# A change to a kernel

A Trainium2 kernel in raw Bass. Each change is traced through the code before it is run; then its result is given, and at the end why.

## The inputs

From the reference program:

~~~python
kernel_name = 'mk_xattn_seq_d2_seqx_r2_98df86'
~~~

The reference program's inputs, by name, type and shape:

~~~text
x: float32 [16, 256, 512]
ctx_1024: float32 [16, 256, 512]
mask_BxSxS2_bk0: bool [16, 256, 256]
L0_xattn_qn_w: float32 [512]
L0_xattn_qn_b: float32 [512]
L0_xattn_cn_w: float32 [512]
L0_xattn_cn_b: float32 [512]
L0_xattn_n2_w: float32 [512]
L0_xattn_n2_b: float32 [512]
L0_xattn_q_w: float32 [512, 512]
L0_xattn_kv_w: float32 [512, 1024]
L0_xattn_proj_w: float32 [512, 512]
L0_xattn_proj_b: float32 [512]
L0_xattn_fc1_w: float32 [512, 2048]
L0_xattn_fc1_b: float32 [2048]
L0_xattn_fc2_w: float32 [2048, 512]
L0_xattn_fc2_b: float32 [512]
L1_xattn_Wq1: float32 [16, 512, 32]
L1_xattn_Wk1: float32 [16, 512, 32]
L1_xattn_Wv1: float32 [16, 512, 32]
L1_xattn_Wq2: float32 [16, 512, 32]
L1_xattn_Wk2: float32 [16, 512, 32]
L1_xattn_Wv2: float32 [16, 512, 32]
L1_xattn_ln1_g: float32 [512]
L1_xattn_ln1_b: float32 [512]
L1_xattn_ln2_g: float32 [512]
L1_xattn_ln2_b: float32 [512]
L1_xattn_ln3_g: float32 [512]
L1_xattn_ln3_b: float32 [512]
L1_xattn_fc1_w: float32 [512, 512]
L1_xattn_fc1_b: float32 [512]
L1_xattn_fc2_w: float32 [512, 512]
L1_xattn_fc2_b: float32 [512]
~~~

## The kernel

This version passes the check below. Parts that the changes do not touch are left out, as marked.

~~~python
from contextlib import ExitStack
import numpy as np
import concourse.bass as bass
from concourse import mybir
F32 = mybir.dt.float32
F32R = mybir.dt.float32r
BF16 = mybir.dt.bfloat16
I32 = mybir.dt.int32
U8 = mybir.dt.uint8
ALU = mybir.AluOpType
ACT = mybir.ActivationFunctionType
AX_X = mybir.AxisListType.X
P = 128
B, S, C = 16, 256, 512
H = 16
DH = C // H
KC = C // P
HC = P // DH
TT = S // P
HID = 4 * C
EPS = 1e-5
SCALE = float(DH) ** -0.5
# ... lines 23 to 25 left out
UNITS = KC * TT * 2
IT = 16
class Chain:
    def __init__(self, eng, sem, head, per):
        self.eng, self.sem, self.head, self.per = eng, sem, head, per
        self.base, self.k, self.entered = 0, 0, False
    def turn(self, b):
# ... lines 33 to 35 left out
        self.base, self.k = self.head + b * self.per, 0
# ... lines 37 to 39 left out
    def wait(self):
        self.eng.wait_ge(self.sem, self.base + self.k)
    def hold(self, s):
        hold(self.eng, self.sem, self.base + self.k, s)
# ... lines 44 to 50 left out
class Signals(dict):
# ... lines 52 to 57 left out
    def close(self):
        self.nc.clear_and_free_semaphores(list(self.values()))
        self.nc.all_engine_barrier()
PASSES = ((0, 0), (0, 1), (1, 0))
def product(pe, out, lhs, rhs):
    last = None
    n = 0
    for k in range(KC):
        for a, c in PASSES:
            last = pe.matmul(out, lhs(k, a), rhs(k, c), start=(n == 0), stop=(n == KC * len(PASSES) - 1))
            n += 1
    return last
def attention_phase(nc, kind, x_src, ctx_src, mask_src, dst, mats, vecs, keep):
    masked_ctx, causal, cross = kind == "mask", kind == "causal", kind == "cross"
    lengths = not masked_ctx
    two = not causal
    NP = 4 if two else 2
    NM = len(mats)
    with ExitStack() as ctx:
        def sb(name, shape, dt=F32):
            return ctx.enter_context(nc.sbuf_tensor(f"{kind}_{name}", shape, dt))
        def bank(name, dt=F32):
            return ctx.enter_context(nc.psum_tensor(f"{kind}_{name}", [P, 512], dt))
        W = [sb(f"w_{part}", [P, NM, KC, C], F32R) for part in ("hi", "lo")]
# ... lines 82 to 86 left out
        xT = [sb(f"xT_{part}", [P, KC, S], F32R) for part in ("hi", "lo")]
        if two:
            c_in = sb("c_in", [P, TT, C])
            cT = [sb(f"cT_{part}", [P, KC, S], F32R) for part in ("hi", "lo")]
        else:
# ... lines 92 to 100 stand in the diff
            m_in = sb("m_in", [P, TT, S], U8)
            mask = sb("mask", [P, TT, S])
            wcol = sb("wcol", [P, 4, KC])
            wq_scale = sb("wq_scale", [P, KC])
            bias_rep = sb("bias_rep", [P, KC, P])
            qk_bias = sb("qk_bias", [P, 2, KC])
# ... lines 107 to 111 left out
            half = sb("half", [P, 4])
            zT = [sb(f"zT_{part}", [P, KC, S], F32R) for part in ("hi", "lo")]
        else:
# ... lines 115 to 121 stand in the diff
            rlen = sb("rlen", [P, HC])
            nan0 = sb("nan0", [P, 2, HC])
            cut = sb("cut", [P, 2, HC, 3 * P if causal else S], BF16)
# ... lines 125 to 133 left out
        if cross:
            x2T = [sb(f"x2T_{part}", [P, KC, S], F32R) for part in ("hi", "lo")]
            h32 = sb("h32", [P, KC, S])
            hT = [sb(f"hT_{part}", [P, KC, S], F32R) for part in ("hi", "lo")]
# ... lines 138 to 141 left out
            m0 = sb("m0", [P, TT])
        SC = [bank(f"scores{i}") for i in range(3)]
        PT = [bank(f"probsT{i}") for i in range(2)]
# ... lines 145 to 150 stand in the diff
        def where_vecs():
            if masked_ctx:
                return [(wcol[:, i, :], (v)) for i, v in enumerate(vecs[0:4])] + [
# ... lines 154 to 162 left out
        def _(sp):
            for to, frm in where_vecs():
                sp.dma_start(to, frm).then_inc(s["vec_loaded"], IT)
            def load_inputs(b, first=False):
                if not first:
                    hold(sp, s["t_ps"], NP * b, s)
                    if lengths:
                        hold(sp, s["x_seen"], b, s)
                sp.dma_start(x_in[:], tokens(x_src, b)).then_inc(s["x_loaded"], IT)
                if two:
                    sp.dma_start(c_in[:], tokens(ctx_src, b)).then_inc(s["c_loaded"], IT)
                if masked_ctx:
                    if not first:
# ... lines 176 to 178 left out
            load_inputs(0, first=True)
            for i, m in enumerate(mats):
                if i >= 2:
                    sp.wait_ge(s["w_hi_done"], i - 1)
                    sp.wait_ge(s["w_lo_done"], i - 1)
                    if masked_ctx and i - 2 < 3:
                        sp.wait_ge(s["bias_ps"], i - 1)
                sp.dma_start(stage[:, i % 2], rows(m)).then_inc(s[f"stage_loaded{i % 2}"], IT)
            def turn(b, last=False):
                sp.dma_start(res[:], tokens(x_src, b)).then_inc(s["res_loaded"], IT)
                if not last:
# ... lines 190 to 195 left out
            turn(B - 1, last=True)
        @block.gpsimd
        def _(pool):
            pool.memset(ident[:], 0.0).then_inc(s["pool_chain"], 1)
            pool.wait_ge(s["pool_chain"], 1)
            pool.affine_select(out=ident[:], in_=ident[:], compare_op=ALU.not_equal, fill=1.0, base=0,
# ... lines 202 to 207 stand in the diff
                          ).then_inc(s["pool_chain"], 1)
                pool.wait_ge(s["pool_chain"], 4)
                pool.tensor_copy(key[:], iota_i[:]).then_inc(s["pool_chain"], 1)
                pool.wait_ge(s["pool_chain"], 5)
                pool.affine_select(out=key[:, 0:P], in_=key[:, 0:P], compare_op=ALU.is_ge, fill=BEYOND, base=0,
                                   pattern=[[-1, P]], channel_multiplier=1).then_inc(s["pool_setup"], 1)
                pool.affine_select(out=key[:, P:3 * P], in_=key[:, P:3 * P], compare_op=ALU.is_ge, fill=BEYOND,
                                   base=P, pattern=[[-1, S]], channel_multiplier=1).then_inc(s["pool_setup"], 1)
                n = 5
            elif cross:
                pool.iota(iota_i[:], pattern=[[1, S]], base=0, channel_multiplier=0).then_inc(s["pool_chain"], 1)
                pool.wait_ge(s["pool_chain"], 3)
                pool.tensor_copy(key[:], iota_i[:]).then_inc(s["pool_setup"], 1)
                n = 3
            pool.wait_ge(s["pool_chain"], n)
            def front(b):
                if masked_ctx:
# ... lines 225 to 227 left out
                    for i in range(4):
                        t = (x_in if i < 2 else c_in)[:, i % 2]
                        pool.tensor_scalar(t, t, mv[:, i, 0:1], rstd[:, i:i + 1], ALU.subtract, ALU.mult
                                           ).then_inc(s["x_ready"], 1)
                if cross:
                    pool.wait_ge(s["c_loaded"], IT * (b + 1))
                    hold(pool, s["x_seen"], b + 1, s)
                    for t in range(TT):
                        pool.tensor_scalar(c_in[:, t], c_in[:, t], m_next[:, t:t + 1], None, ALU.mult
                                           ).then_inc(s["c_masked"], 1)
            def turn(b, last=False):
                if not last:
                    front(b + 1)
                if masked_ctx:
                    pool.wait_ge(s["res_loaded"], IT * (b + 1))
                    for t in range(TT):
                        pool.tensor_tensor(res[:, t], res[:, t], p_bias[:], ALU.add).then_inc(s["res_biased"], 1)
                if causal or cross:
# ... lines 246 to 249 left out
            if masked_ctx:
# ... lines 251 to 254 left out
            turn(B - 1, last=True)
        @block.scalar
        def _(act):
            act.wait_ge(s["vec_loaded"], IT * NV)
            if masked_ctx:
                act.wait_ge(s["setup"], 1)
            for i in range(NM):
                act.wait_ge(s[f"stage_loaded{i % 2}"], IT * (i // 2 + 1))
                st = stage[:, i % 2]
                for k in range(KC):
                    if masked_ctx and i < 3:
                        sc = wq_scale[:, k:k + 1] if i == 0 else wcol[:, 2, k:k + 1]
                        ins = act.activation(W[0][:, i, k], st[:, k], ACT.Identity, scale=sc)
                    else:
                        ins = act.activation(W[0][:, i, k], st[:, k], ACT.Copy, scale=-SCALE if i == 0 else 1.0)
                ins.then_inc(s["w_hi_done"], 1)
# ... lines 271 to 291 stand in the diff
                    for t in range(TT):
                        act.wait_ge(s["v_ps"], TT * b + t + 1)
                        if not first:
                            act.wait_ge(s["av_done"], UNITS * b)
                        act.activation(V[:, t, :, 0:DH], SC[1 + t][:].rearrange("p (h d) -> p h d", h=H), ACT.Copy
                                       ).then_inc(s["v_ready"], 1)
            def width(u):
                return P if causal and (u // 2) % 2 == 0 else S
            def exps(b, u):
                act.wait_ge(s["masked"], UNITS * b + u + 1)
                w = width(u)
                for j in range(2):
                    ins = act.activation(prob[:, u % 3, j, 0:w], SC[u % 3][:, j * w:(j + 1) * w], ACT.Exp,
                                         bias=low[:, u % 3, j:j + 1], scale=-1.0)
                ins.then_inc(s["exp_done"], 1)
# ... lines 307 to 335 stand in the diff
                        act.activation(x2T[0][:, 2 * p:2 * p + 2, :],
                                       SC[p][:].rearrange("p (c t) -> p c t", c=2), ACT.Copy
                                       ).then_inc(s["post_hi"], 1)
                    for p in range(2):
                        act.wait_ge(s["f1_ps"], 2 * b + p + 1)
                        for i in range(2):
                            m = 2 * p + i
                            ins = act.activation(h32[:, m, :], SC[2 - p][:, i * S:(i + 1) * S], ACT.Relu,
                                                 bias=f1b[:, m:m + 1])
                        ins.then_inc(s["f1_act"], 1)
            for k in range(NP):
                turned(0, k)
# ... lines 348 to 355 stand in the diff
        @block.vector
        def _(dve):
            head = {"mask": 2, "causal": 5, "cross": 5}[kind]
            per = {"mask": 6, "causal": 27, "cross": 33}[kind]
            chain = Chain(dve, s["chain"], head, per)
            dve.wait_ge(s["vec_loaded"], IT * NV)
            if masked_ctx:
                dve.tensor_scalar(wq_scale[:], wcol[:, 0, :], -SCALE, None, ALU.mult).then_inc(s["setup"], 1)
            else:
                dve.sem_inc(s["setup"], 1)
            for part in range(2):
                dve.memset(K[part][:].bitcast(F32), 0.0)
            if masked_ctx:
                dve.memset(bias_rep[:], 1.0)
# ... lines 370 to 376 stand in the diff
                for k in range(KC):
                    ins = dve.tensor_scalar(bias_rep[:, k, :], bias_rep[:, k, :], wcol[:, 3, k:k + 1], None, ALU.mult)
                ins.then_inc(s["setup"], 1)
            for i in range(NM):
# ... lines 381 to 383 left out
                for k in range(KC):
                    if masked_ctx and i < 3:
# ... lines 386 to 388 left out
                    ins = dve.scalar_tensor_tensor(out=W[1][:, i, k], in0=st[:, k], scalar=sc, in1=hi[:, k],
                                                   op0=ALU.mult, op1=ALU.subtract)
                ins.then_inc(s["w_lo_done"], 1)
                if masked_ctx and i < 3:
                    dve.wait_ge(s["bias_ps"], i + 1)
                    if i == 0:
                        dve.tensor_scalar(qk_bias[:, 0, :], G[:, 0:KC], -SCALE, None, ALU.mult
                                          ).then_inc(s["bias_done"], 1)
                    elif i == 1:
                        dve.tensor_copy(qk_bias[:, 1, :], G[:, 0:KC]).then_inc(s["bias_done"], 1)
                    else:
                        dve.tensor_copy(v_bias[:], O[:]).then_inc(s["bias_done"], 1)
            def front(b):
                if masked_ctx:
# ... lines 403 to 412 left out
                    dve.tensor_scalar(rstd[:], mv[:, :, 1], EPS, None, ALU.add).then_inc(s["var_ready"], 1)
# ... lines 414 to 416 left out
                    chain.wait()
                    dve.tensor_scalar(m_next[:], big[:], 0.0, None, ALU.not_equal).then_inc(s["x_seen"], 1)
            def turned(b, k):
# ... lines 420 to 451 stand in the diff
                                  ).then_inc(s["flags_done"], 1)
            def cuts(b, c):
                r = c % 2
                dve.wait_ge(s["len_ps"], KC * b + c + 1)
                dve.tensor_copy(lens[:], M[:, 16:16 + HC]).then_inc(s["len_read"], 1)
                dve.wait_ge(s["len_read"], KC * b + c + 1)
                chain.done(dve.reciprocal(rlen[:], lens[:]))
                chain.wait()
                dve.tensor_scalar(nan0[:, r, :], rlen[:], 0.0, None, ALU.mult)
                for j in range(HC):
                    ins = dve.tensor_scalar(cut[:, r, j, :], key[:], lens[:, j:j + 1], BIG, ALU.is_ge, ALU.mult)
                chain.done(ins)
                chain.wait()
            def values(b, first=False):
                if masked_ctx:
                    for t in range(TT):
                        dve.wait_ge(s["v_ps"], TT * b + t + 1)
                        if not first:
                            dve.wait_ge(s["av_done"], UNITS * b)
                        dve.tensor_tensor(V[:, t, :, 0:DH], SC[1 + t][:].rearrange("p (h d) -> p h d", h=H),
                                          v_bias[:].rearrange("p (h d) -> p h d", h=H), ALU.add
                                          ).then_inc(s["v_ready"], 1)
            def mask_floats(b):
                dve.wait_ge(s["m_loaded"], IT * (b + 1))
                dve.tensor_scalar(mask[:], m_in[:], F32_MAX, None, ALU.mult).then_inc(s["m_ready"], 1)
            def masks_and_minima(b, u):
                c, qt, pr = u // 4, (u // 2) % 2, u % 2
                if masked_ctx and u == 0:
                    dve.wait_ge(s["m_ready"], b + 1)
                hold(dve, s["s_ready"], UNITS * b + u + 1, s)
                for j in range(2):
                    if masked_ctx:
                        w, extra = S, mask[:, qt, :]
                    elif causal:
                        w = P if qt == 0 else S
                        extra = cut[:, c % 2, 2 * pr + j, (P if qt else 0):(3 * P if qt else P)]
                    else:
                        w, extra = S, cut[:, c % 2, 2 * pr + j, :]
                    sc = SC[u % 3][:, j * w:(j + 1) * w]
# ... lines 491 to 500 stand in the diff
                chain.wait()
                if lengths:
                    for t in range(TT):
                        ins = dve.tensor_tensor(rs[:, t, :], rs[:, t, :], nan0[:, c % 2, :], ALU.add)
                    chain.done(ins)
                    chain.wait()
                    for t in range(TT):
                        ins = dve.tensor_scalar(rs[:, t, :], rs[:, t, :], m_cur[:, t:t + 1], None, ALU.mult)
                    chain.done(ins)
                    chain.wait()
                dve.tensor_tensor(z[:, :, c * P:(c + 1) * P].rearrange("p t (h d) -> p t h d", h=HC),
                                  Ov[:, :, :, 0:DH], rs[:].unsqueeze(3).to_broadcast([P, TT, HC, DH]), ALU.mult
                                  ).then_inc(s["z_done"], 1)
            def layer_norm(gain, shift, b, n, i):
# ... lines 515 to 522 left out
                dve.tensor_scalar(rstd[:], mv[:, :, 1], EPS, None, ALU.add).then_inc(s["lnvar"], 1)
                for t in range(TT):
                    ins = dve.scalar_tensor_tensor(out=res[:, t], in0=res[:, t], scalar=mv[:, t, 0:1], in1=gain[:],
                                                   op0=ALU.subtract, op1=ALU.mult)
# ... lines 527 to 529 left out
                for t in range(TT):
                    ins = dve.scalar_tensor_tensor(out=res[:, t], in0=res[:, t], scalar=rstd[:, t:t + 1],
                                                   in1=shift[:], op0=ALU.mult, op1=ALU.add)
                return ins
            def post(b):
                if masked_ctx:
                    for p in range(2):
                        dve.wait_ge(s["post_hi"], 2 * b + p + 1)
                        dve.tensor_tensor(zT[1][:, 2 * p:2 * p + 2, :], SC[p][:].rearrange("p (c t) -> p c t", c=2),
                                          zT[0][:, 2 * p:2 * p + 2, :].bitcast(F32), ALU.subtract
                                          ).then_inc(s["post_lo"], 1)
                else:
                    dve.wait_ge(s["res_loaded"], IT * (b + 1))
                    dve.wait_ge(s["z_done"], KC * (b + 1) + 1)
                    for t in range(TT):
                        ins = dve.tensor_tensor(res[:, t], res[:, t], z[:, t], ALU.add)
# ... lines 546 to 548 left out
                    if causal:
# ... lines 550 to 552 left out
            def project(b):
                for t in range(TT):
# ... lines 555 to 557 left out
                    ins = dve.tensor_tensor(res[:, t], PT[t][:], res[:, t], ALU.add)
                ins.then_inc(s["out_ready"], 1)
            def feed_forward(b):
                for p in range(2):
                    dve.wait_ge(s["post_hi"], 2 * b + p + 1)
                    dve.tensor_tensor(x2T[1][:, 2 * p:2 * p + 2, :], SC[p][:].rearrange("p (c t) -> p c t", c=2),
                                      x2T[0][:, 2 * p:2 * p + 2, :].bitcast(F32), ALU.subtract
                                      ).then_inc(s["post_lo"], 1)
                for p in range(2):
                    sl = slice(2 * p, 2 * p + 2)
                    dve.wait_ge(s["f1_act"], 2 * b + p + 1)
                    dve.tensor_copy(hT[0][:, sl, :], h32[:, sl, :]).then_inc(s["f1_hi"], 1)
                    dve.wait_ge(s["f1_hi"], 2 * b + p + 1)
                    dve.tensor_tensor(hT[1][:, sl, :], h32[:, sl, :], hT[0][:, sl, :].bitcast(F32), ALU.subtract
                                      ).then_inc(s["f1_lo"], 1)
                for t in range(TT):
                    dve.wait_ge(s["proj_ps"], TT * b + t + 1)
                    chain.done(dve.tensor_tensor(z[:, t], PT[t][:], f2b[:], ALU.add))
                chain.wait()
                for t in range(TT):
                    ins = dve.scalar_tensor_tensor(out=res[:, t], in0=z[:, t], scalar=m0[:, t:t + 1], in1=res[:, t],
                                                   op0=ALU.mult, op1=ALU.add)
# ... lines 580 to 582 left out
            def rows_kept(b, nb):
                chain.done(dve.tensor_copy(m_cur[:], m_next[:]))
                if causal:
                    chain.done(dve.tensor_copy(keep[:, bass.ds(nb * TT, TT)], m_next[:]))
                if cross:
                    chain.done(dve.tensor_copy(m0[:], keep[:, bass.ds(nb * TT, TT)]))
# ... lines 589 to 621 stand in the diff
                    feed_forward(b)
                if lengths and not last:
                    rows_kept(b, b + 1)
            dve.sem_inc(s["z_done"], 1)
# ... lines 626 to 637 stand in the diff
            with dve.Fori(0, B - 1) as b:
                turn(b)
            turn(B - 1, last=True)
        @block.tensor
        def _(pe):
            pe.wait_ge(s["pool_setup"], 1)
            if masked_ctx:
                pe.wait_ge(s["vec_loaded"], IT * NV)
                pe.wait_ge(s["setup"], 3)
                for i in range(3):
                    pe.wait_ge(s[f"stage_loaded{i % 2}"], IT * (i // 2 + 1))
                    if i < 2:
                        if i:
                            pe.wait_ge(s["bias_done"], i)
                        for m in range(KC):
                            for k in range(KC):
                                ins = pe.matmul(G[:, m:m + 1], stage[:, i % 2, k, m * P:(m + 1) * P],
# ... lines 655 to 661 left out
            def turn_over(b, k, first=False):
                src = x_in if k < 2 else c_in
                if k % 2 == 0:
                    if masked_ctx:
                        pe.wait_ge(s["x_ready"], 4 * b + k + 2)
                    elif k == 0:
# ... lines 668 to 681 stand in the diff
                for t in range(TT):
                    yield_value(b, t)
            def yield_value(b, t):
                if t == 0:
# ... lines 686 to 693 stand in the diff
                pe.wait_ge(s["e0_in"], KC * b + c + 1)
                for kt in range(TT):
                    ins = pe.matmul(M[:, kt * HC:(kt + 1) * HC], K32[:, kt * P:(kt + 1) * P], Q0[:],
                                    start=True, stop=True)
                ins.then_inc(s["e0_ps"], 1)
            def count(b, c):
                pe.wait_ge(s["flags_done"], KC * b + c + 1)
                for kt in range(TT):
                    ins = pe.matmul(M[:, 16:16 + HC], ones[:], flags[:, kt, :], start=(kt == 0), stop=(kt == TT - 1))
                ins.then_inc(s["len_ps"], 1)
            def scores(b, u):
                c, qt, pr = u // 4, (u // 2) % 2, u % 2
                w = P if causal and qt == 0 else S
                if u % 4 == 0:
                    pe.wait_ge(s["qk_lo"], KC * b + c + 1)
# ... lines 709 to 713 left out
                for a, k in PASSES:
                    ins = pe.matmul(SC[u % 3][:, 0:2 * w].rearrange("p (h k) -> p h k", h=2),
                                    Q[a][:, c % 2, qt * P:(qt + 1) * P], K[k][:, c % 2, 2 * pr:2 * pr + 2, 0:w],
                                    start=(n == 0), stop=(n == 2))
                    n += 1
                ins.then_inc(s["s_ready"], 1)
# ... lines 720 to 725 stand in the diff
                        ins = pe.transpose(PT[u % 2][:, n * P:(n + 1) * P], prob[:, u % 3, j, kt * P:(kt + 1) * P],
                                           ident[:])
                        n += 1
                ins.then_inc(s["pt_ready"], 1)
# ... lines 730 to 779 stand in the diff
                            pe.wait_ge(s["v_ready"], TT * (b + 2) - 1)
                        for i in range(2):
# ... lines 782 to 787 left out
                if masked_ctx:
                    for t in range(TT):
                        product(pe, PT[t][:], lambda k, a: zT[a][:, k, t * P:(t + 1) * P],
                                lambda k, p: W[p][:, 3, k, :]).then_inc(s["proj_ps"], 1)
                if cross:
                    for p in range(2):
                        if p == 0 and not last:
# ... lines 795 to 801 left out
                    for t in range(TT):
                        product(pe, PT[t][:], lambda k, a: hT[a][:, k, t * P:(t + 1) * P],
                                lambda k, p: W[p][:, 4, k, :]).then_inc(s["proj_ps"], 1)
            for k in range(NP):
                turn_over(0, k, first=True)
# ... lines 807 to 814 stand in the diff
                count(0, 0)
            with pe.Fori(0, B - 1) as b:
                turn(b)
            turn(B - 1, last=True)
def mlp_phase(nc, x_src, dst, w1, w2, n_w, n_b, b1, b2):
# ... lines 820 to 825 left out
    with ExitStack() as ctx:
        def sb(name, shape, dt=F32):
            return ctx.enter_context(nc.sbuf_tensor(f"mlp_{name}", shape, dt))
        def bank(name):
            return ctx.enter_context(nc.psum_tensor(f"mlp_{name}", [P, 512], F32))
        W1 = [sb(f"w1_{part}", [P, KC, HID], F32R) for part in ("hi", "lo")]
        W2 = [sb(f"w2_{part}", [P, MH, C], F32R) for part in ("hi", "lo")]
        x = sb("x", [P, NT, C])
        xn = sb("xn", [P, NT, C])
        xT = [sb(f"xT_{part}", [P, KC, N], F32R) for part in ("hi", "lo")]
        h32 = sb("h32", [P, 2, N])
        hT = [sb(f"hT_{part}", [P, 2, N], F32R) for part in ("hi", "lo")]
# ... lines 838 to 849 left out
        TB = [bank(f"turned{i}") for i in range(2)]
# ... lines 851 to 859 left out
        def _(sp):
            for to, frm in ((ncol[:, 0, :], (n_w)), (ncol[:, 1, :], (n_b)), (b1col[:], (b1)),
                            (b2r[:], b2.partition_broadcast(P))):
                sp.dma_start(to, frm).then_inc(s["vec_loaded"], IT)
# ... lines 864 to 870 left out
            def turn(b, last=False):
                if not last:
# ... lines 873 to 881 left out
            turn(TURNS - 1, last=True)
        @block.gpsimd
        def _(pool):
# ... lines 885 to 887 left out
            pool.affine_select(out=ident[:], in_=ident[:], compare_op=ALU.not_equal, fill=1.0, base=0,
                               pattern=[[-1, P]], channel_multiplier=1).then_inc(s["pool_setup"], 1)
# ... lines 890 to 892 left out
            def residual(b, first=False):
                if not first:
                    pool.wait_ge(s["stored"], IT * b)
                for t in range(NT):
                    pool.tensor_tensor(y[:, t], x[:, t], b2r[:], ALU.add).then_inc(s["x_biased"], 1)
# ... lines 898 to 900 left out
            residual(0, first=True)
# ... lines 902 to 905 left out
        def _(act):
            act.wait_ge(s["vec_loaded"], 4 * IT)
            for i in range(8):
                act.wait_ge(s[f"stage_loaded{i % 2}"], IT * (i // 2 + 1))
                for k in range(4):
                    src = stages[i % 2][:, k, :]
                    dst_w = part_of(0, i)[:, k, :]
                    if i < 4:
                        ins = act.activation(dst_w, src, ACT.Identity, scale=ncol[:, 0, k:k + 1])
                    else:
                        ins = act.activation(dst_w, src, ACT.Copy)
                ins.then_inc(s["w_hi"], 1)
            def turned(b, k):
                act.wait_ge(s["t_ps"], KC * b + k + 1)
                act.activation(xT[0][:, k, :], TB[k % 2][:], ACT.Copy).then_inc(s["t_hi"], 1)
            def gelu(b, m):
                act.wait_ge(s["f1_ps"], MH * b + m + 1)
                act.activation(h32[:, m % 2, :], F1[m % 2][:], ACT.Gelu, bias=hb[:, m:m + 1]).then_inc(s["gelu"], 1)
            for k in range(KC):
                turned(0, k)
            act.wait_ge(s["bias_done"], 1)
            with act.Fori(0, TURNS - 1) as b:
                for m in range(MH):
                    gelu(b, m)
                for k in range(KC):
                    turned(b + 1, k)
# ... lines 932 to 934 left out
        def _(dve):
            dve.sem_inc(s["acc_read"], 1)
            def norm(b):
# ... lines 938 to 946 left out
                dve.tensor_scalar(rstd[:], mv[:, :, 1], EPS, None, ALU.add).then_inc(s["var_ready"], 1)
            def apply(b):
                dve.wait_ge(s["rstd_ready"], b + 1)
                for t in range(NT):
                    dve.tensor_scalar(xn[:, t], x[:, t], mv[:, t, 0:1], rstd[:, t:t + 1], ALU.subtract, ALU.mult
                                      ).then_inc(s["xn_ready"], 1)
            def turned(b, k):
                dve.wait_ge(s["t_hi"], KC * b + k + 1)
                dve.tensor_tensor(xT[1][:, k, :], TB[k % 2][:], xT[0][:, k, :].bitcast(F32), ALU.subtract
                                  ).then_inc(s["t_lo"], 1)
            def split(b, m):
# ... lines 958 to 961 left out
                dve.tensor_tensor(hT[1][:, r, :], h32[:, r, :], hT[0][:, r, :].bitcast(F32), ALU.subtract
                                  ).then_inc(s["h_lo"], 1)
            def finish(b):
                dve.wait_ge(s["x_biased"], NT * (b + 1))
                for t in range(NT):
                    dve.wait_ge(s["acc_ready"], NT * b + t + 1)
                    ins = dve.tensor_tensor(y[:, t], ACC[t][:], y[:, t], ALU.add)
# ... lines 969 to 972 left out
            for i in range(8):
                dve.wait_ge(s["w_hi"], i + 1)
                for k in range(4):
                    src = stages[i % 2][:, k, :]
                    hi = part_of(0, i)[:, k, :].bitcast(F32)
                    if i < 4:
                        ins = dve.scalar_tensor_tensor(out=part_of(1, i)[:, k, :], in0=src, scalar=ncol[:, 0, k:k + 1],
                                                       in1=hi, op0=ALU.mult, op1=ALU.subtract)
                    else:
                        ins = dve.tensor_tensor(part_of(1, i)[:, k, :], src, hi, ALU.subtract)
                ins.then_inc(s["w_lo"], 1)
            dve.wait_ge(s["bias_ps"], 4)
            dve.tensor_tensor(hb[:], F1[0][:, 0:MH], b1col[:], ALU.add).then_inc(s["bias_done"], 1)
            dve.wait_ge(s["w_lo"], 8)
            apply(0)
            for k in range(KC):
                turned(0, k)
            with dve.Fori(0, TURNS - 1) as b:
# ... lines 991 to 996 left out
                for k in range(KC):
                    turned(b + 1, k)
# ... lines 999 to 1003 left out
        def _(pe):
# ... lines 1005 to 1013 left out
            pe.wait_ge(s["pool_setup"], 1)
            def turn_over(b, k, first=False):
                if k == 0:
                    pe.wait_ge(s["xn_ready"], NT * (b + 1))
                if k >= 2:
                    pe.wait_ge(s["t_lo"], KC * b + k - 1)
                for t in range(NT):
                    ins = pe.transpose(TB[k % 2][:, t * P:(t + 1) * P], xn[:, t, k * P:(k + 1) * P], ident[:])
                ins.then_inc(s["t_ps"], 1)
# ... lines 1023 to 1037 left out
            def turn(b, last=False):
# ... lines 1039 to 1045 left out
                if not last:
                    pe.wait_ge(s["t_lo"], KC * (b + 2))
# ... lines 1048 to 1052 left out
            pe.wait_ge(s["t_lo"], KC)
# ... lines 1054 to 1103 left out
~~~

## The check

Each version is built for the chip and then run in the instruction-level simulator with its race detector on. The run must end, and the outputs must be finite and agree with the reference within bounds. A version can fail by a data race, a semaphore race, a deadlock, NaN or inf, wrong values, a read of memory that it has not written, or a refusal by the build. The simulator fills memory that was never written with NaN and refuses most reads of bytes that still belong to an earlier tile.

## Change 1, to the kernel above

~~~diff
--- before.py
+++ after.py
@@ -92,9 +92,10 @@
             cT = xT
         Q = [sb(f"q_{part}", [P, 2, S], F32R) for part in ("hi", "lo")]
         K = [sb(f"k_{part}", [P, 2, HC, S], F32R) for part in ("hi", "lo")]
+        K32 = sb("k32", [P, S])
         V = sb("v", [P, TT, H, DH + 1])
         prob = sb("prob", [P, 3, 2, S])
-        probT = sb("probT", [P, 2, 512])
+        probT = sb("probT", [P, 3, 512])
         low = sb("low", [P, 3, 2])
         rs = sb("rs", [P, TT, HC])
         if masked_ctx:
@@ -115,7 +116,7 @@
             ones = sb("ones", [P, P], BF16)
             iota_i = sb("iota_i", [P, 3 * P if causal else S], I32)
             key = sb("key", [P, 3 * P if causal else S], BF16)
-            K32 = sb("k32", [P, S])
+            head_of = sb("head_of", [P, HC])
             Q0 = sb("q0", [P, HC])
             flags = sb("flags", [P, TT, HC], BF16)
             lens = sb("lens", [P, HC])
@@ -145,6 +146,7 @@
         O = bank("attended")
         G = bank("qk")
         M = bank("small")
+        TB = [G, M]
         Ov = O[:, 0:TT * HC * (DH + 1)].rearrange("p (t h d) -> p t h d", t=TT, h=HC)
         s = Signals(nc, kind)
         ctx.callback(s.close)
@@ -202,6 +204,14 @@
                                pattern=[[-1, P]], channel_multiplier=1).then_inc(s["pool_setup"], 1)
             pool.memset(half[:], -0.5).then_inc(s["pool_chain"], 1)
             n = 2
+            if lengths:
+                pool.memset(head_of[:], 1.0).then_inc(s["head_chain"], 1)
+                pool.wait_ge(s["head_chain"], 1)
+                pool.affine_select(out=head_of[:], in_=head_of[:], compare_op=ALU.is_ge, fill=0.0, base=0,
+                                   pattern=[[-DH, HC]], channel_multiplier=1).then_inc(s["head_chain"], 1)
+                pool.wait_ge(s["head_chain"], 2)
+                pool.affine_select(out=head_of[:], in_=head_of[:], compare_op=ALU.is_ge, fill=0.0, base=DH - 1,
+                                   pattern=[[DH, HC]], channel_multiplier=-1).then_inc(s["pool_setup"], 1)
             if causal:
                 pool.iota(iota_i[:, 0:P], pattern=[[1, P]], base=0, channel_multiplier=0).then_inc(s["pool_chain"], 1)
                 pool.iota(iota_i[:, P:3 * P], pattern=[[1, S]], base=0, channel_multiplier=0
@@ -271,21 +281,16 @@
             def turned(b, k):
                 act.wait_ge(s["t_ps"], NP * b + k + 1)
                 to = (xT if k < 2 else cT)[0][:, 2 * (k % 2):2 * (k % 2) + 2, :]
-                act.activation(to, M[:].rearrange("p (c t) -> p c t", c=2), ACT.Copy).then_inc(s["t_hi"], 1)
+                act.activation(to, TB[k % 2][:].rearrange("p (c t) -> p c t", c=2), ACT.Copy
+                               ).then_inc(s["t_hi"], 1)
             def qk(b, c):
                 act.wait_ge(s["qk_ps"], KC * b + c + 1)
-                r = c % 2
                 if masked_ctx:
-                    act.activation(Q[0][:, r, :], G[:, 0:S], ACT.Identity, bias=qk_bias[:, 0, c:c + 1])
+                    act.activation(K32[:], G[:, S:2 * S], ACT.Identity, bias=qk_bias[:, 1, c:c + 1])
+                    ins = act.activation(Q[0][:, c % 2, :], G[:, 0:S], ACT.Identity, bias=qk_bias[:, 0, c:c + 1])
                 else:
-                    act.activation(Q[0][:, r, :], G[:, 0:S], ACT.Copy)
-                for j in range(HC):
-                    a, z1 = j * DH, (j + 1) * DH
-                    if masked_ctx:
-                        ins = act.activation(K[0][a:z1, r, j, :], G[a:z1, S:2 * S], ACT.Identity,
-                                             bias=qk_bias[a:z1, 1, c:c + 1])
-                    else:
-                        ins = act.activation(K[0][a:z1, r, j, :], G[a:z1, S:2 * S], ACT.Copy)
+                    act.activation(K32[:], G[:, S:2 * S], ACT.Copy)
+                    ins = act.activation(Q[0][:, c % 2, :], G[:, 0:S], ACT.Copy)
                 ins.then_inc(s["qk_hi"], 1)
             def values(b, first=False):
                 if not masked_ctx:
@@ -307,29 +312,26 @@
             def copy(b, u):
                 act.wait_ge(s["pt_ready"], UNITS * b + u + 1)
                 n = 2 * width(u)
-                act.activation(probT[:, u % 2, 0:n], PT[u % 2][:, 0:n], ACT.Copy).then_inc(s["copied_act"], 1)
+                act.activation(probT[:, u % 3, 0:n], PT[u % 2][:, 0:n], ACT.Copy).then_inc(s["copied"], 1)
             def turn(b, last=False):
                 for t in range(UNITS + 3):
+                    if t >= 3:
+                        copy(b, t - 3)
                     if t < UNITS:
                         exps(b, t)
-                    if t >= 2 and (t - 2) % 2 == 1 and t - 2 < UNITS:
-                        copy(b, t - 2)
                     if t % 4 == 1 and t // 4 < KC - 1:
                         qk(b, t // 4 + 1)
-                    if not last and 12 <= t < 12 + NP:
-                        turned(b + 1, t - 12)
+                    if not last and 13 <= t < 13 + NP:
+                        turned(b + 1, t - 13)
                 if not last:
+                    qk(b + 1, 0)
                     values(b + 1)
-                    if not masked_ctx:
-                        qk(b + 1, 0)
                 if masked_ctx:
                     for p in range(2):
                         act.wait_ge(s["post_ps"], 2 * b + p + 1)
                         act.activation(zT[0][:, 2 * p:2 * p + 2, :],
                                        SC[p][:].rearrange("p (c t) -> p c t", c=2), ACT.Copy
                                        ).then_inc(s["post_hi"], 1)
-                    if not last:
-                        qk(b + 1, 0)
                 if cross:
                     for p in range(2):
                         act.wait_ge(s["post_ps"], 2 * b + p + 1)
@@ -348,8 +350,8 @@
             act.wait_ge(s["setup"], 2)
             if masked_ctx:
                 act.wait_ge(s["bias_done"], 3)
+            qk(0, 0)
             values(0, first=True)
-            qk(0, 0)
             with act.Fori(0, B - 1) as b:
                 turn(b)
             turn(B - 1, last=True)
@@ -370,7 +372,6 @@
             else:
                 dve.memset(ones[:], 1.0)
                 dve.memset(big[:], BIG)
-                dve.memset(Q0[:], 0.0)
             dve.memset(V[:, :, :, DH:DH + 1], 1.0).then_inc(s["setup"], 1)
             dve.wait_ge(s["setup"], 2)
             if masked_ctx:
@@ -420,32 +421,35 @@
                 dve.wait_ge(s["t_hi"], NP * b + k + 1)
                 dst_t = (xT if k < 2 else cT)
                 sl = slice(2 * (k % 2), 2 * (k % 2) + 2)
-                dve.tensor_tensor(dst_t[1][:, sl, :], M[:].rearrange("p (c t) -> p c t", c=2),
+                dve.tensor_tensor(dst_t[1][:, sl, :], TB[k % 2][:].rearrange("p (c t) -> p c t", c=2),
                                   dst_t[0][:, sl, :].bitcast(F32), ALU.subtract).then_inc(s["t_lo"], 1)
-            def qk(b, c):
+            def query0(b, c):
+                dve.wait_ge(s["qk_hi"], KC * b + c + 1)
+                dve.tensor_scalar(Q0[:], head_of[:], G[:, 0:1], None, ALU.mult).then_inc(s["e0_in"], 1)
+            def keys_hi(b, c):
                 r = c % 2
                 dve.wait_ge(s["qk_hi"], KC * b + c + 1)
-                if lengths:
-                    for j in range(HC):
-                        a, z1 = j * DH, (j + 1) * DH
-                        dve.tensor_copy(Q0[a:z1, j:j + 1], G[a:z1, 0:1])
-                    dve.tensor_copy(K32[:], G[:, S:2 * S]).then_inc(s["e0_in"], 1)
+                for j in range(HC):
+                    part = slice(j * DH, (j + 1) * DH)
+                    ins = dve.tensor_copy(K[0][part, r, j, :], K32[part, :])
+                ins.then_inc(s["k_hi"], 1)
                 if masked_ctx:
                     dve.scalar_tensor_tensor(out=Q[1][:, r, :], in0=G[:, 0:S], scalar=qk_bias[:, 0, c:c + 1],
-                                             in1=Q[0][:, r, :].bitcast(F32), op0=ALU.add, op1=ALU.subtract)
+                                             in1=Q[0][:, r, :].bitcast(F32), op0=ALU.add, op1=ALU.subtract
+                                             ).then_inc(s["q_lo"], 1)
                 else:
-                    dve.tensor_tensor(Q[1][:, r, :], G[:, 0:S], Q[0][:, r, :].bitcast(F32), ALU.subtract)
-                for j in range(HC):
-                    a, z1 = j * DH, (j + 1) * DH
-                    if masked_ctx:
-                        ins = dve.scalar_tensor_tensor(out=K[1][a:z1, r, j, :], in0=G[a:z1, S:2 * S],
-                                                       scalar=qk_bias[a:z1, 1, c:c + 1],
-                                                       in1=K[0][a:z1, r, j, :].bitcast(F32),
-                                                       op0=ALU.add, op1=ALU.subtract)
-                    else:
-                        ins = dve.tensor_tensor(K[1][a:z1, r, j, :], G[a:z1, S:2 * S],
-                                                K[0][a:z1, r, j, :].bitcast(F32), ALU.subtract)
-                ins.then_inc(s["qk_lo"], 1)
+                    dve.tensor_tensor(Q[1][:, r, :], G[:, 0:S], Q[0][:, r, :].bitcast(F32), ALU.subtract
+                                      ).then_inc(s["q_lo"], 1)
+            def keys_lo(b, c, heads=range(HC)):
+                r = c % 2
+                if heads[0] == 0:
+                    dve.wait_ge(s["k_hi"], KC * b + c + 1)
+                for j in heads:
+                    part = slice(j * DH, (j + 1) * DH)
+                    ins = dve.tensor_tensor(K[1][part, r, j, :], K32[part, :], K[0][part, r, j, :].bitcast(F32),
+                                            ALU.subtract)
+                if heads[-1] == HC - 1:
+                    ins.then_inc(s["qk_lo"], 1)
             def nonzero(b, c):
                 dve.wait_ge(s["e0_ps"], KC * b + c + 1)
                 dve.tensor_scalar(flags[:].rearrange("p t h -> p (t h)"), M[:, 0:TT * HC], 0.0, None, ALU.not_equal
@@ -491,10 +495,6 @@
                     ins = dve.tensor_tensor_reduce(sc, sc, extra, 1.0, F32_MAX, ALU.add, ALU.min,
                                                    low[:, u % 3, j:j + 1])
                 ins.then_inc(s["masked"], 1)
-            def copy(b, u):
-                dve.wait_ge(s["pt_ready"], UNITS * b + u + 1)
-                n = 2 * (P if causal and (u // 2) % 2 == 0 else S)
-                dve.tensor_copy(probT[:, u % 2, 0:n], PT[u % 2][:, 0:n]).then_inc(s["copied_dve"], 1)
             def attended(b, c):
                 dve.wait_ge(s["av_done"], UNITS * b + 4 * (c + 1))
                 chain.done(dve.reciprocal(rs[:], Ov[:, :, :, DH]))
@@ -589,33 +589,44 @@
                 chain.wait()
             def turn(b, last=False):
                 chain.turn(b)
-                for t in range(UNITS + 3):
+                for t in range(UNITS + 2):
+                    c, i = t // 4, t % 4
+                    ahead = c + 1 < KC
+                    if lengths and i == 0 and 1 <= c < KC:
+                        cuts(b, c)
+                    if lengths and i == 2 and ahead:
+                        query0(b, c + 1)
+                    if lengths and i == 3 and ahead:
+                        nonzero(b, c + 1)
+                    if i == 3 and ahead:
+                        keys_lo(b, c + 1, (0, 1))
+                    if not last and 14 <= t < 14 + NP:
+                        turned(b + 1, t - 14)
                     if t < UNITS:
                         masks_and_minima(b, t)
-                    if t >= 2 and (t - 2) % 2 == 0 and t - 2 < UNITS:
-                        copy(b, t - 2)
-                    if t % 4 == 1 and t // 4 < KC - 1:
-                        qk(b, t // 4 + 1)
-                    if lengths and t % 4 == 2 and t // 4 < KC - 1:
-                        nonzero(b, t // 4 + 1)
-                    if lengths and t % 4 == 3 and t // 4 < KC - 1:
-                        cuts(b, t // 4 + 1)
-                    if t % 4 == 2 and t >= 6:
-                        attended(b, t // 4 - 1)
+                    if i == 2 and ahead:
+                        keys_hi(b, c + 1)
+                    if i == 3 and ahead:
+                        keys_lo(b, c + 1, (2, 3))
+                    if i == 3 and c >= 1:
+                        attended(b, c - 1)
                     if not last and t == 5:
                         front(b + 1)
-                    if not last and 12 <= t < 12 + NP:
-                        turned(b + 1, t - 12)
+                if masked_ctx and not last:
+                    mask_floats(b + 1)
+                if not last:
+                    if lengths:
+                        query0(b + 1, 0)
+                    keys_hi(b + 1, 0)
+                    keys_lo(b + 1, 0)
+                    if lengths:
+                        nonzero(b + 1, 0)
+                attended(b, KC - 1)
                 if not last:
                     values(b + 1)
-                if masked_ctx and not last:
-                    mask_floats(b + 1)
                 post(b)
-                if not last:
-                    qk(b + 1, 0)
-                    if lengths:
-                        nonzero(b + 1, 0)
-                        cuts(b + 1, 0)
+                if lengths and not last:
+                    cuts(b + 1, 0)
                 if masked_ctx:
                     project(b)
                 if cross:
@@ -626,12 +637,15 @@
             front(0)
             for k in range(NP):
                 turned(0, k)
-            values(0, first=True)
             if masked_ctx:
                 mask_floats(0)
-            qk(0, 0)
             if lengths:
-                dve.wait_ge(s["pool_setup"], 3 if causal else 2)
+                dve.wait_ge(s["pool_setup"], 4 if causal else 3)
+                query0(0, 0)
+            keys_hi(0, 0)
+            keys_lo(0, 0)
+            values(0, first=True)
+            if lengths:
                 nonzero(0, 0)
                 cuts(0, 0)
                 rows_kept(0, 0)
@@ -668,14 +682,14 @@
                         pe.wait_ge(s["x_loaded"], IT * (b + 1))
                     else:
                         pe.wait_ge(s["c_masked"], TT * (b + 1))
-                if not (first and k == 0):
-                    pe.wait_ge(s["t_lo"], NP * b + k)
-                if k == 0 and lengths and not first:
+                if k >= 2:
+                    pe.wait_ge(s["t_lo"], NP * b + k - 1)
+                if k == 1 and lengths and not first:
                     pe.wait_ge(s["len_read"], KC * b)
                 for i in range(2):
                     ch = 2 * (k % 2) + i
                     for t in range(TT):
-                        ins = pe.transpose(M[:, i * S + t * P:i * S + (t + 1) * P],
+                        ins = pe.transpose(TB[k % 2][:, i * S + t * P:i * S + (t + 1) * P],
                                            src[:, t, ch * P:(ch + 1) * P], ident[:])
                 ins.then_inc(s["t_ps"], 1)
             def values(b):
@@ -686,8 +700,17 @@
                     pe.wait_ge(s["t_lo"], NP * (b + 1))
                 product(pe, SC[1 + t][:], lambda k, a: cT[a][:, k, t * P:(t + 1) * P],
                         lambda k, c: W[c][:, 2, k, :]).then_inc(s["v_ps"], 1)
-            def qk(b, c):
+            def queries(b, c):
+                if c == 0:
+                    pe.wait_ge(s["t_lo"], NP * b + 2 if two else NP * (b + 1))
+                    if two:
+                        pe.wait_ge(s["t_lo"], NP * b + 3)
+                elif c >= 2:
+                    pe.wait_ge(s["q_lo"], KC * b + c)
                 product(pe, G[:, 0:S], lambda k, a: W[a][:, 0, k, c * P:(c + 1) * P], lambda k, p: xT[p][:, k, :])
+            def keys(b, c):
+                if c == 0:
+                    pe.wait_ge(s["t_lo"], NP * (b + 1))
                 product(pe, G[:, S:2 * S], lambda k, a: W[a][:, 1, k, c * P:(c + 1) * P],
                         lambda k, p: cT[p][:, k, :]).then_inc(s["qk_ps"], 1)
             def energies0(b, c):
@@ -720,6 +743,8 @@
             def turn_probs(b, u):
                 w = P if causal and (u // 2) % 2 == 0 else S
                 pe.wait_ge(s["exp_done"], UNITS * b + u + 1)
+                if u >= 2:
+                    pe.wait_ge(s["copied"], UNITS * b + u - 1)
                 n = 0
                 for j in range(2):
                     for kt in range(w // P):
@@ -730,50 +755,54 @@
             def attend(b, u):
                 c, qt, pr = u // 4, (u // 2) % 2, u % 2
                 nk = 1 if causal and qt == 0 else TT
-                if u % 2:
-                    pe.wait_ge(s["copied_act"], UNITS // 2 * b + u // 2 + 1)
-                else:
-                    pe.wait_ge(s["copied_dve"], UNITS // 2 * b + u // 2 + 1)
+                pe.wait_ge(s["copied"], UNITS * b + u + 1)
                 if u % 4 == 0:
                     pe.wait_ge(s["z_done"], KC * b + c + 1)
                 for j in range(2):
                     hh = 2 * pr + j
                     for kt in range(nk):
-                        ins = pe.matmul(Ov[:, qt, hh, :], probT[:, u % 2, (j * nk + kt) * P:(j * nk + kt + 1) * P],
+                        ins = pe.matmul(Ov[:, qt, hh, :], probT[:, u % 3, (j * nk + kt) * P:(j * nk + kt + 1) * P],
                                         V[:, kt, HC * c + hh, :], start=(kt == 0), stop=(kt == nk - 1))
                 ins.then_inc(s["av_done"], 1)
             def turn(b, last=False):
-                for t in range(UNITS + 3):
+                for t in range(UNITS + 4):
+                    c, i = t // 4, t % 4
                     if t < UNITS:
                         scores(b, t)
-                    if t % 4 == 0 and t // 4 < KC - 1:
-                        qk(b, t // 4 + 1)
-                    if lengths and t % 4 == 2 and t // 4 < KC - 1:
-                        energies0(b, t // 4 + 1)
-                    if lengths and t % 4 == 3 and t // 4 < KC - 1:
-                        count(b, t // 4 + 1)
-                    if not last and 12 <= t < 12 + NP:
-                        turn_over(b + 1, t - 12)
-                    if not last and t in (UNITS, UNITS + 1):
-                        yield_value(b + 1, t - UNITS)
                     if 2 <= t < UNITS + 2:
                         turn_probs(b, t - 2)
-                    if t >= 3:
-                        attend(b, t - 3)
-                if not last:
-                    qk(b + 1, 0)
+                    if t >= 4:
+                        attend(b, t - 4)
+                    if t == 0:
+                        queries(b, 1)
+                    if i == 3 and c + 2 < KC:
+                        queries(b, c + 2)
+                    if i == 0 and c + 1 < KC:
+                        keys(b, c + 1)
+                    if lengths and i == 2 and c + 1 < KC:
+                        energies0(b, c + 1)
+                    if lengths and i == 3 and c + 1 < KC:
+                        count(b, c + 1)
+                    if not last:
+                        if 12 <= t < 12 + NP:
+                            turn_over(b + 1, t - 12)
+                        if t == UNITS:
+                            queries(b + 1, 0)
+                        if t == UNITS + 1:
+                            keys(b + 1, 0)
+                        if t == UNITS + 2:
+                            yield_value(b + 1, 0)
+                        if t == UNITS + 3:
+                            if lengths:
+                                energies0(b + 1, 0)
+                                count(b + 1, 0)
+                            yield_value(b + 1, 1)
                 if masked_ctx:
                     pe.wait_ge(s["z_done"], KC * (b + 1) + 1)
                     src, dst_t = z, zT
                 elif cross:
-                    if not last:
-                        energies0(b + 1, 0)
-                        count(b + 1, 0)
                     pe.wait_ge(s["res_done"], b + 1)
                     src, dst_t = res, x2T
-                if causal and not last:
-                    energies0(b + 1, 0)
-                    count(b + 1, 0)
                 if masked_ctx or cross:
                     for p in range(2):
                         if p == 1 and not last:
@@ -807,8 +836,9 @@
             pe.wait_ge(s["w_lo_done"], NM)
             if masked_ctx:
                 pe.wait_ge(s["bias_done"], 3)
+            queries(0, 0)
+            keys(0, 0)
             values(0)
-            qk(0, 0)
             if lengths:
                 pe.wait_ge(s["setup"], 2)
                 energies0(0, 0)
~~~

### Trace

1. The hunks in order.
- Buffers: `K32` now exists in all three phases (1 KiB), `probT` goes from 2 to 3 slots (+2 KiB), `head_of` is new ([128,4] fp32, 16 B).
- PSUM: `TB = [G, M]`. No bank is added, so the count stays 3 SC + 2 PT + O, G, M = 8.
- Pool: builds `head_of` and adds one `pool_setup` increment plus `head_chain`.
- ACT: `turned` reads `TB[k % 2]`; `qk` writes `K32` and `Q[0]`; ACT does every probT copy, under `copied`; `qk(b+1,0)` moves before `values(b+1)`.
- DVE: the Q0 memset goes; `query0`, `keys_hi`, `keys_lo` replace `qk`, with new `k_hi` and `q_lo`; its copy goes; the schedule is reordered.
- PE: transposes alternate G and M; `queries`/`keys` are split; `attend` lags by 4.

2. `head_of`. The first select keeps p - 32j >= 0, the second 31 + 32j - p >= 0, so column j is one on partitions 32j..32j+31. Pool waits on `head_chain` 1 and 2 between the steps. `pool_setup` totals are causal 1+1+2 = 4 and cross 1+1+1 = 3, matching `4 if causal else 3`. PE's wait for 1 is still met first by `ident`.

3. `query0` multiplies `head_of` by `G[:, 0:1]`, a pointer scalar in PSUM. The Trainium skill's Vector and PSUM texts describe [P,1] pointer scalars, PSUM ones included, and do not count them against the one-PSUM-tensor limit. The other operand is in SBUF. All of Q0 is written, so dropping the memset leaves no unwritten byte.

4. Is Q0 or K32 overwritten while in use? `query0(c+1)` follows `nonzero(c)`, which waited for `e0_ps`. ACT writes K32 for chunk c+1 after `qk_ps`, from `keys(b,c+1)` at PE trip 4c. That trip begins with `scores(b,4c)` waiting for `qk_lo >= 4b+c+1`, after the `keys_lo(c)` reads; `energies0(c)` is earlier on PE. Chunk (b+1,0) comes after `scores(b,12)`. No overlap remains.

5. Bank G. `queries(b,1)` carries no wait, but `scores(b,0)` in the same trip waited `qk_lo` 4b+1, behind chunk 0's DVE reads, which followed `qk_hi`. `queries(b,2)` at trip 3 waits `q_lo` 4b+2, from `keys_hi(b,1)` at DVE trip 2; `queries(b,3)` at trip 7 waits 4b+3, from DVE trip 6. Q and K groups do not interleave: `queries(2)` completes at trip 3 and `keys(2)` runs at trip 4. The second group's start clears bits, not data, so the finished Q half stands.

6. Transposes into G and M. k=0 at trip 12 writes G after `scores(b,12)` waited `qk_lo` 4b+4, covering chunk 3's readers. k=1 at trip 13 writes M after `len_read >= 4(b+1)`, from `cuts(b,3)` at DVE trip 12. k=2 waits `t_lo` 4(b+1)+1 and k=3 waits +2, the previous user of each bank. `queries(b+1,0)` waits +2 then +3, so G's k=2 image has been read. Causal waits for both of its turns. In the mask prologue, could k=0 hit G while the bias is still read? `x_ready` needs statistics from `front(0)`, which DVE runs after all three bias reads.

7. Bank M for counts. `energies0(c+1)` waits `e0_in`, issued at DVE trip 4c+2, after `cuts(c)` at trip 4c copied `lens`. For (b+1,0), `query0` follows every `turned` on DVE. `count` waits `flags_done`. These close the conflicts.

8. Buffers K and Q. DVE writes K[0] for chunk c+1 at trip 4c+2, after `masks_and_minima` held for that score; scores of chunk c-1, the same slot, are complete. `keys_lo` waits `k_hi` on its first half; the second half follows it. Each K row is written on 32 partitions starting at a multiple of 32, both SBUF inputs in one quadrant.

9. Probability path. `turn_probs(u)` waits `copied` 16b+u-1, so copy(u-2), the same PT bank, has finished. Copy u writes probT[u%3] after `pt_ready`; PE put `attend(u-3)` at trip u+1, before `turn_probs(u)` at u+2, and the skill's TensorE page says matmuls complete in program order. At the wrap, slot 0 is used by unit 15 and next unit 0; `attend(b,15)` precedes the next transposes. PT in the mask and cross tails is read by DVE before the next masks, hence before `exp_done`.

10. Deadlock, middle: DVE trip 6 `query0(b,2)` needs ACT trip 5, which needs PE `keys(b,2)` at trip 4 and mask 5. PE trip 6 needs that `e0_in`, issued before mask 6. PE trip 8's `attend(4)` needs `attended(b,0)` at DVE trip 7, which needs `attend(3)` at PE trip 7. No cycle appears.

11. Deadlock, tail: DVE turns 14..17 follow ACT turns 13..16 and PE turns 12..15. PE trip 15 waits DVE trip 15's `turned(1)`, fed by ACT trip 14. Trip 17 `keys` waits DVE trip 17. Trip 19 waits `e0_in` and `flags_done`, both issued before DVE's `attended(b,3)`; `attend(15)` is already issued on PE by then. It drains.

12. `cuts` slots: `cuts(c)` at 4c writes slot c%2 after `attended(c-2)` at 4c-1. Chain steps per turn stay 3+1 for cuts and four `attended`, so `per` is unchanged.

13. Removed ordering: `qk_lo` for (b+1,0) used to imply `values(b+1)` and `post(b)`. V itself is safe: `attend(b+1,0)` waits `copied`, issued by ACT after its `values`; in mask, masks on DVE follow `values`. SC in mask and cross: PE's later products consume zT or x2T and hT, produced after those SC reads; their exact waits stand partly in left-out lines. Causal has no such product: `scores(b+1,1)` rewrites SC[1] while ACT may still read values. Only the left-out lines of `scores`, between the `qk_lo` wait and the PASSES loop, could hold a `v_ready` or similar wait. They are not shown, so no fault is claimed.

14. Space: cross grows 2 KiB plus 16 B. The full total cannot be formed from the printed lines.

15. Forecast: no printed line gives a fault. The riskiest new access is the causal `scores(b+1,1)` write to SC[1] against the ACT read; its closure rests on unseen lines. Next is the G transpose at trip 12, closed by `pe.wait_ge(s["qk_lo"], KC * b + c + 1)`. A pass is expected, with a data race the main alternative.

Verdict before the run: it passes the check (chance of passing: 77 in 100).

### Result

The version passed the check.

## Why change 1 passed

A near version failed with a data race:

~~~text
PsumBankConflict: PSUM bank conflict (core 0): PE WRITE(mask_qk) and the earlier Activation READ(mask_qk) both use PSUM bank 6, partitions 0-31, and nothing orders them: the earlier instruction is Activation instruction #28 and engine PE is only synchronized with Activation instructions through #26.
Prior Instruction I-217 : ACT Activation out=[dt.float32r@mask_q_hi_set+256:[[512, 128], [1, 256]]] in=[dt.float32@mask_qk_set:[[512, 128], [1, 256]], dt.float32@mask_qk_bias_set+1:[[8, 128], [1, 1]], 1, 0] func=ActivationFunctionType.Identity  update:S[mask_qk_hi]++1
[cut]
~~~

From that version to this one:

~~~diff
--- before.py
+++ after.py
@@ -436,7 +436,9 @@
                 if masked_ctx:
                     dve.scalar_tensor_tensor(out=Q[1][:, r, :], in0=G[:, 0:S], scalar=qk_bias[:, 0, c:c + 1],
-                                             in1=Q[0][:, r, :].bitcast(F32), op0=ALU.add, op1=ALU.subtract)
+                                             in1=Q[0][:, r, :].bitcast(F32), op0=ALU.add, op1=ALU.subtract
+                                             ).then_inc(s["q_lo"], 1)
                 else:
-                    dve.tensor_tensor(Q[1][:, r, :], G[:, 0:S], Q[0][:, r, :].bitcast(F32), ALU.subtract)
+                    dve.tensor_tensor(Q[1][:, r, :], G[:, 0:S], Q[0][:, r, :].bitcast(F32), ALU.subtract
+                                      ).then_inc(s["q_lo"], 1)
             def keys_lo(b, c, heads=range(HC)):
                 r = c % 2
@@ -704,4 +706,6 @@
                     if two:
                         pe.wait_ge(s["t_lo"], NP * b + 3)
+                elif c >= 2:
+                    pe.wait_ge(s["q_lo"], KC * b + c)
                 product(pe, G[:, 0:S], lambda k, a: W[a][:, 0, k, c * P:(c + 1) * P], lambda k, p: xT[p][:, k, :])
             def keys(b, c):
~~~

The easiest place to break is bank G. PE now issues `queries(b, c + 2)` at trip 4c+3, separately from `keys`. At trip 3 it overwrites `G[:, 0:S]` for chunk 2, while chunk 1's image must still be read by ACT into `Q[0]`, and by DVE through `query0` and for `Q[1]`. The wait `qk_lo` 4b+1 in `scores(b, 0)` covers chunk 0 only.

The near run shows the gap. ACT #28 writes `mask_q_hi` at +256 with bias column +1, so it is chunk 1's `Q[0]` read of `mask_qk`. The PE write is likely `queries(0, 2)`. PE knew ACT only through #26, likely the second `Exp` of unit 1, which `turn_probs(b, 1)` awaits through `exp_done`; `qk(b, 1)` comes after it on ACT.

The added `pe.wait_ge(s["q_lo"], KC * b + c)` closes it. For c = 2 it needs 4b+2, which comes from chunk 1's `Q[1]` instruction. DVE issues that after waiting for `qk_hi` 4b+2, so the ACT read has ended, and the DVE read ends with the increment itself. For c = 3 it needs 4b+3.

The deciding rule is in the message and on the PSUM skill page: accesses by two engines to one bank and quadrant must be ordered.

The trace in hindsight. The forecast was right. Step 5 decided it: it matched `queries(b,2)` at trip 3 with `q_lo` 4b+2 and `queries(b,3)` at trip 7 with 4b+3, and both recount correctly. 

Step 13 rested on the left-out lines of `scores`. The pass settles for the simulator that the causal SC[1] rewrite is ordered, though the wait that does it is not printed. Step 6's claim about `front(0)` rests partly on left-out statistics lines. Step 14 could form no total; the pass settles that the buffers fit. Behaviour on a chip is not run.

To carry over. When a PSUM write is moved earlier than the wait that used to cover it, check for each chunk that a wait covers every engine still reading that bank, here both ACT and DVE on G, with the count of the previous chunk.
